# A change to a kernel

A Trainium2 kernel in raw Bass. Each change is traced through the code before it is run; then its result is given, and at the end why.

## The inputs

From the reference program:

~~~python
kernel_name = 'mk_flamingo_gated_d1_seqx_r2_c312c7'
~~~

The reference program's inputs, by name, type and shape:

~~~text
x: float32 [16, 224, 512]
ctx_1024: float32 [16, 750, 512]
g_xattn: float32 [1]
g_ffn: float32 [1]
L0_xattn_Wq: float32 [512, 512]
L0_xattn_Wk: float32 [512, 512]
L0_xattn_Wv: float32 [512, 512]
L0_xattn_Wo: float32 [512, 512]
L0_ffn_w1: float32 [8, 512, 2048]
L0_ffn_b1: float32 [8, 2048]
L0_ffn_w2: float32 [8, 2048, 512]
L0_ffn_b2: float32 [8, 512]
~~~

## The kernel

This version passes the check below. Parts that the changes do not touch are left out, as marked.

~~~python
from contextlib import ExitStack
import concourse.bass as bass
from concourse import mybir
F32 = mybir.dt.float32
F32R = mybir.dt.float32r
I32 = mybir.dt.int32
ALU = mybir.AluOpType
ACT = mybir.ActivationFunctionType
P = 128
HI, LO = 0, 1
TERMS = ((HI, HI), (HI, LO), (LO, HI))
RSQRT_SEED = float(0x5F3759DF)
EPS = 1e-5
def rsqrt_steps(nc, y, v, tmp, var):
    yield lambda: nc.vector.tensor_scalar(v, var, EPS, None, ALU.add)
    yield lambda: nc.vector.tensor_scalar(y.bitcast(I32), v.bitcast(I32), -0.5, RSQRT_SEED, ALU.mult, ALU.add)
    for _ in range(3):
        yield lambda: nc.vector.scalar_tensor_tensor(out=tmp, in0=y, scalar=-0.5, in1=y, op0=ALU.mult, op1=ALU.mult)
# ... lines 19 to 24 stand in the diff
    S = 3 * io["ctxT"].shape[3] // KT
    HEADS = 4
    HD = P // HEADS
    LT = L // 2
    SC = S // 3
    ST = S // 6
    STEPS = KT * 3
    SCALE = float(HD) ** -0.5
    E, C, _, _ = io["w1"].shape
    FC = 2 * P
# ... lines 35 to 70 stand in the diff
        if known(b, -1):
            return FILL_FIRST
        if known(b, 0):
            return FILL_0
# ... lines 75 to 81 stand in the diff
    def bank_of(b, kind, i):
        if known(b, 0):
# ... lines 84 to 87 left out
    def target(b, kind, i):
        return {"K": b + (i + AHEAD) // STEPS, "V": b + (i < 2), "Q": b + (i < KT), "T": b + 1}.get(kind, b - 1)
# ... lines 90 to 98 stand in the diff
        return (i + AHEAD) % STEPS
    def attends(b):
        return not isinstance(b, int) or 0 <= b < B
    def follows(b):
# ... lines 103 to 108 stand in the diff
        if not isinstance(value, int) or value > 0:
            eng.wait_ge(sem_, value)
    def alone(eng, sem_, value):
        at(eng, sem_, value)
        own(eng)
    def batches(eng, body):
        body(-1, -1, 1)
        body(0, 0, 0)
        body(1, 0, 1)
        for h in range(1, (B - 2) // 2):
            body(2 * h, h, 0)
            body(2 * h + 1, h, 1)
        body(B - 2, (B - 2) // 2, 0)
        body(B - 1, (B - 2) // 2, 1)
        body(B, B // 2, 0)
# ... lines 124 to 129 left out
    with ExitStack() as ctx:
        def sb(name, shape, dt=F32):
            return ctx.enter_context(nc.sbuf_tensor(name, shape, dt))
        def sem(name):
            return ctx.enter_context(nc.semaphore(name))
        scores_ps = ctx.enter_context(nc.psum_tensor("scores_ps", [P, HEADS, 512], F32))
        heads_ps = ctx.enter_context(nc.psum_tensor("heads_ps", [P, 512], F32))
# ... lines 137 to 141 left out
        q_stage = sb("q_stage", [P, 2, 2, L], F32R)
        k_st3 = sb("k_st3", [3 * HD, 3, HEADS, SC], F32R)
        q_st3 = sb("q_st3", [3 * HD, 2, HEADS, L], F32R)
        v_sb = sb("v_sb", [P, 8, D])
# ... lines 146 to 165 stand in the diff
        HALF = (KT // 2) * D
        probs_flat = probs[:].rearrange("p a h l -> p (a h l)")
# ... lines 168 to 186 left out
        xt = w["Q"][:].rearrange("p a t d -> p (a t d)")[:, 0:2 * KT * T].rearrange("p (a t l) -> p a t l", a=2, t=KT)
        xt_raw = [ctx_raw[:, r, 0:2 * T].rearrange("p (t l) -> p t l", t=2) for r in range(2)]
# ... lines 189 to 194 stand in the diff
        hid_ps = [fill_ps[:, 0, :], fill_ps[:, 1, :], fill_ps[:, 2, :], heads_ps[:]]
        def fill_bank(b, kind, i):
# ... lines 197 to 199 left out
        s_w_in = [sem(f"w_in{r}") for r in range(2 * len(w))]
        s_w_hi, s_w_lo = sem("w_hi"), sem("w_lo")
        s_ctx_in = [sem(f"ctx_in{r}") for r in range(2)]
        s_ctx_hi, s_ctx_lo = sem("ctx_hi_s"), sem("ctx_lo_s")
        s_x_in, s_xr_in, s_g_in, s_gate = sem("x_in"), sem("xr_in"), sem("g_in_s"), sem("gate_s")
# ... lines 205 to 217 stand in the diff
        s_k_st = [sem(f"k_stored{r}") for r in range(RING)]
        s_q_st = [sem(f"q_stored{mt}") for mt in range(KT)]
        s_scores, s_probs, s_av = sem("scores_full"), sem("probs_ready"), sem("av_done")
        s_o_hi, s_o_lo = sem("oT_hi"), sem("oT_lo")
        s_stat_st, s_x1T_st = sem("stat_stored"), sem("x1T_stored")
        s_norm_in, s_centred, s_normed = sem("norm_in"), sem("xt_centred"), sem("xt_normed")
        s_ew_in = {(m, r): sem(f"w{m}_in{r}") for m in (1, 2) for r in range(2)}
        s_ew_hi = {m: sem(f"w{m}_hi") for m in (1, 2)}
        s_ew_lo = {m: sem(f"w{m}_lo") for m in (1, 2)}
        s_xt_in, s_xt_hi, s_xt_lo = sem("xt_in"), sem("xt_hi"), sem("xt_lo")
        s_b1_in, s_b2_in, s_res_in = sem("b1_in"), sem("b2_in"), sem("res_in")
        s_hid_full, s_gelu, s_h_hi, s_h_lo = sem("hid_full"), sem("gelu_ready"), sem("hid_hi"), sem("hid_lo")
# ... lines 230 to 237 left out
        def _(sp):
            def load_ctx(n, h, par, c):
                alone(sp, s_ctx_lo, 3 * n + c - 1)
# ... lines 241 to 248 stand in the diff
                alone(sp, s_scores, STEPS * n + j - 2)
                for t, half in enumerate((HI, LO, HI)):
                    sp.dma_start(k_st3[t * HD:(t + 1) * HD, r].bitcast(F32),
                                 scr["k"][j % RING, half].rearrange("(j p) s -> p j s", p=HD)).then_inc(s_k_in[r], 16)
# ... lines 253 to 261 left out
            def body(b, h, par):
                nh, npar = (h, 1) if par == 0 else (h + 1, 0)
                for s in range(STEPS):
# ... lines 265 to 273 left out
                        expert_start()
                    if known(b, B - 1) and s == 5:
# ... lines 276 to 305 stand in the diff
                    alone(sp, s_x1T_st, 16 * NB)
                alone(sp, s_xt_lo, 2 * e)
# ... lines 308 to 314 left out
            def load_norm(e):
                if known(e, 0):
# ... lines 317 to 334 stand in the diff
                    alone(sp, s_av, STEPS * B)
                sp.dma_start(raw_of(e, 1, c), io["w1"][bass.ds(e, 1), c].rearrange("a p f -> p (a f)")
# ... lines 337 to 351 left out
            def expert(e):
                for c in range(C):
# ... lines 354 to 356 left out
                        load_w1(e, c)
# ... lines 358 to 363 stand in the diff
                    if c == 3 and not known(e, E - 1):
                        load_xt(e + 1)
                        load_norm(e + 1)
                    if c == 5:
# ... lines 368 to 371 left out
                        for i in range(NB):
                            sp.dma_start(resT[:, :, i * L:(i + 1) * L],
                                         scr["x1T"][bass.ds(e * NB + i, 1)].rearrange("b p t l -> p (b t) l")
                                         ).then_inc(s_res_in, 16)
# ... lines 376 to 382 stand in the diff
            load_w(4)
# ... lines 384 to 387 left out
            sp.dma_start(g_in[:, 0:1], io["g_xattn"].partition_broadcast(P)).then_inc(s_g_in, 16)
# ... lines 389 to 391 left out
            for dt in range(KT):
                sp.wait_ge(s_out, KT * (E - 1) + dt + 1)
                sp.dma_start(out[E - 1, :, dt, :], outT[:, dt, :]).then_inc(s_last_stored, 16)
            sp.wait_ge(s_last_stored, 16 * KT)
        @block.gpsimd
        def _(pool):
            nc.gpsimd.memset(ident[:], 0.0).then_inc(s_ident, 1)
# ... lines 399 to 404 stand in the diff
                at(pool, s_q_in[mt % 2], 16 * COPIES * (2 * n + mt // 2 - 1))
                own(pool)
                pool.dma_start(scr["q"][mt].rearrange("h p l -> p h l"), q_stage[:, mt % 2].bitcast(F32)
                               ).then_inc(s_q_st[mt], 16)
            def store_k(b, i):
                n, j = target(b, "K", i), step_of(i)
                alone(pool, done["K"], nth("K", b, i))
                at(pool, s_k_in[(j - RING) % 3], 16 * COPIES * (4 * n + (j - RING) // 3 + 1))
                own(pool)
# ... lines 414 to 438 stand in the diff
            for mt in range(KT):
                pool.wait_ge(s_q_st[mt], 16 * B)
            pool.wait_ge(s_stored, 16 * (E - 1))
        @block.tensor
        def _(pe):
            def three_terms(out_, lhsT, rhs, halves=None):
                for kt in range(KT):
                    if halves is not None and kt % (KT // 2) == 0:
                        pe.wait_ge(s_w_lo, halves + 2 * kt // KT + 1)
                    for t, (a, c) in enumerate(TERMS):
                        last = pe.matmul(out_, lhsT(kt, a), rhs(kt, c), start=(kt == 0 and t == 0),
                                         stop=(kt == KT - 1 and t == 2))
                return last
# ... lines 452 to 478 left out
            def heads(b, par, h):
# ... lines 480 to 482 left out
                for mt in (2 * h, 2 * h + 1):
                    cols = slice(mt % 2 * L, (mt % 2 + 1) * L)
                    for pair in range(3):
                        step = 3 * mt + pair
                        pe.wait_ge(s_probs, STEPS * b + step + 1)
                        for t in range(2):
                            for j in range(HEADS):
                                last = pe.matmul(heads_ps[j * HD:(j + 1) * HD, cols],
# ... lines 491 to 493 left out
                        last.then_inc(s_av, 1)
            def fill(b, kind, i):
                bank_free(b, kind, i)
                ps = fill_bank(b, kind, i)
                n = target(b, kind, i)
                if kind == "T":
# ... lines 500 to 506 stand in the diff
                    if mt == 0:
                        pe.wait_ge(s_ctx_lo, 3 * n + c + 1)
                    if known(b, -1) and step_of(i) == 0:
                        first = {"halves": 0}
                    last = three_terms(ps[:, 0:SC], lambda kt, a: w["K"][:, a, kt, mt * P:(mt + 1) * P],
                                       lambda kt, a: ctx_hl[:, c, a, kt, :], **first)
                elif kind == "V":
                    c, r = i % 6 // 2, i % 2
                    first = {}
                    if r == 0:
                        pe.wait_ge(s_ctx_lo, 3 * n + c + 1)
                    if known(b, -1):
                        first = {"halves": 4}
                    last = three_terms(ps[0:ST, :], lambda kt, a: ctx_hl[:, c, a, kt, r * ST:(r + 1) * ST],
                                       lambda kt, a: w["V"][:, a, kt, :], **first)
                elif kind == "Q":
                    if i == 0 and known(b, -1):
                        pe.wait_ge(done["T"], 2)
                    elif i == 0:
                        pe.wait_ge(s_x_lo, n)
                    first = {}
                    if known(b, -1) and i == 0:
# ... lines 529 to 548 stand in the diff
                    if attends(b):
                        scores(b, s)
                    if s == 0 and follows(b):
                        heads(b - 1, 1 - par, 1)
# ... lines 553 to 569 stand in the diff
            def hidden(e, c, k, halves=(0, 1)):
                slot = c % 2
                if 0 not in halves:
                    hidden_half(e, c, k, 1)
                    return
                if k == 0:
                    pe.wait_ge(s_ew_lo[1], C * e + c + 1)
                    if c == 0:
                        pe.wait_ge(s_xt_lo, 2 * (e + 1))
                bank = 2 * (c % 2) + k
                if known(e, 0) and bank == 3 and c == 1:
                    pe.wait_ge(s_o_lo, 2 * B)
                elif known(e, 0) and c < 2:
                    kind, i = [(kind, i) for _, kind, i in fills(B - 1) if bank_of(B - 1, kind, i) == bank][-1]
                    pe.wait_ge(done[kind], nth(kind, B - 1, i))
                at(pe, s_gelu, 2 * (C * e + c - 2) + k + 1)
                for half in halves:
                    hidden_half(e, c, k, half)
            def hidden_half(e, c, k, half):
                slot, bank = c % 2, 2 * (c % 2) + k
                for kt in range(half * KT // 2, (half + 1) * KT // 2):
                    for t, (a, d) in enumerate(TERMS):
                        last = pe.matmul(hid_ps[bank][:, 0:T], w1[:, slot, a, kt, k * P:(k + 1) * P], xt[:, d, kt, :],
                                         start=(kt == 0 and t == 0), stop=(kt == KT - 1 and t == 2))
                if half == 1:
                    last.then_inc(s_hid_full, 1)
            def y(e, c):
                slot = c % 2
                pe.wait_ge(s_ew_lo[2], C * e + c + 1)
                pe.wait_ge(s_h_lo, C * e + c + 1)
                if c == 0:
# ... lines 601 to 608 stand in the diff
                            last = pe.matmul(y_ps[:, dt, 0:T], w2[:, slot, a, k, dt * P:(dt + 1) * P],
                                             hid_hl[:, slot, d, k, :], start=(c == 0 and k == 0 and t == 0),
                                             stop=(c == C - 1 and k == 1 and t == 2))
                    last.then_inc(s_y, 1)
# ... lines 613 to 624 left out
        def _(act):
# ... lines 626 to 647 left out
            def leave(b, kind, i):
# ... lines 649 to 651 left out
                ps = fill_bank(b, kind, i)
                n = target(b, kind, i)
                if kind == "T":
                    nc.scalar.copy(xnT[:, HI, :, i * LT:(i + 1) * LT],
                                   ps[:, 0:KT * LT].rearrange("p (t l) -> p t l", l=LT)).then_inc(hi["T"], 1)
                elif kind == "K":
                    j = step_of(i)
                    at(act, s_k_st[(j - 3) % RING], 16 * (2 * n + (j - 3) // RING + 1))
                    nc.scalar.copy(k_stage[:, j % 3, HI, :], ps[:, 0:SC]).then_inc(hi["K"], 1)
# ... lines 661 to 681 stand in the diff
                nc.scalar.copy(v_sb[0:ST, v_place(1 - par if i < 2 else par, i % 6), :], fill_bank(b, "V", i)[0:ST, :]).then_inc(done["V"], 1)
            def body(b, h, par):
                nh, npar = (h, 1) if par == 0 else (h + 1, 0)
# ... lines 685 to 690 stand in the diff
                        o_hi(b, 0)
                    for kind, i in fills_at(b, s):
                        if kind == "V":
# ... lines 694 to 704 stand in the diff
                            ctx_hi(0, 0, 0, CTX_HI[s])
                        if s == 11:
                            act.wait_ge(s_g_in, 32)
                            nc.scalar.activation(gate[:], g_in[:], ACT.Tanh).then_inc(s_gate, 1)
# ... lines 709 to 721 left out
                        e_hi(0, 2, 0)
# ... lines 723 to 728 stand in the diff
                    act.wait_ge(full["Q"], 4 * B)
                for half in range(2):
                    act.wait_ge(s_normed, 2 * e + half + 1)
                    nc.scalar.copy(xt[:, HI, 2 * half:2 * half + 2, :], xt_raw[half]).then_inc(s_xt_hi, 1)
            def e_hi(e, m, c):
                slot = c % 2
# ... lines 735 to 771 left out
        def _(dve):
            def ctx_lo(n, par, c):
                dve.wait_ge(s_ctx_hi, 3 * n + c + 1)
                nc.vector.tensor_tensor(ctx_chunk(c, LO), ctx_raw[:, chunk_place(par, c)], ctx_chunk(c, HI).bitcast(F32),
                                        ALU.subtract).then_inc(s_ctx_lo, 1)
            def w_lo(n):
                dve.wait_ge(s_w_hi, n + 1)
# ... lines 779 to 824 stand in the diff
                bc = [x_mr[:, m, :].unsqueeze(1).broadcast_to([P, KT, L]) for m in range(2)]
                nc.vector.tensor_tensor(x_t, x_t, bc[0], ALU.subtract).then_inc(s_x_cent, 1)
                dve.wait_ge(s_x_cent, n)
                nc.vector.tensor_tensor(x_t, x_t, bc[1], ALU.mult).then_inc(s_x_norm, 1)
# ... lines 829 to 835 left out
            def leave(b, kind, i):
# ... lines 837 to 848 left out
                elif kind == "Q":
                    nc.vector.tensor_tensor(q_stage[:, i % 2, LO, :], ps[:, 0:L], q_stage[:, i % 2, HI, :].bitcast(F32),
                                            ALU.subtract).then_inc(done["Q"], 1)
                elif kind == "O":
                    dve.wait_ge(full["O"], nth("O", b, i))
                    if i == 0:
# ... lines 855 to 863 stand in the diff
                    if s == 0 and follows(b):
# ... lines 865 to 869 left out
                    if known(b, -1):
                        for n in W_LO.get(s, ()):
                            w_lo(n)
                        if s in CTX_LO:
# ... lines 874 to 891 stand in the diff
                            normalise(0)
# ... lines 893 to 901 left out
                        e_lo(0, 2, 0)
# ... lines 903 to 908 stand in the diff
                    nc.vector.tensor_tensor(xt[:, LO, 2 * half:2 * half + 2, :], xt_raw[half],
                                            xt[:, HI, 2 * half:2 * half + 2, :].bitcast(F32), ALU.subtract
                                            ).then_inc(s_xt_lo, 1)
            def e_lo(e, m, c):
                slot = c % 2
# ... lines 914 to 917 left out
            def split_hidden(e, c):
                slot = c % 2
# ... lines 920 to 954 left out
            def expert(e):
                first = known(e, 0)
# ... lines 957 to 960 left out
                for c in range(2 if first else 0, C):
                    if c + 1 < C:
# ... lines 963 to 968 stand in the diff
                        add_bias(e)
# ... lines 970 to 976 left out
def build(nc, io, out):
    B, L, D = io["x"].shape
    S = 3 * io["ctxT"].shape[3] * 128 // D
    scr = {
# ... lines 981 to 987 stand in the diff
           L0_ffn_w2, L0_ffn_b2):
# ... lines 989 to 992 left out
    E, F = L0_ffn_b1.shape
    D = L0_ffn_b2.shape[1]
    B, S, _ = ctx_1024.shape
# ... lines 996 to 1013 left out
    arrays, io = {}, {}
# ... lines 1015 to 1017 left out
        io[name] = nc.dram_tensor(f"{name}_in", a.shape, mb.dt.from_np(a.dtype), kind="ExternalInput").ap()
# ... lines 1019 to 1023 left out
~~~

## The check

Each version is built for the chip and then run in the instruction-level simulator with its race detector on. The run must end, and the outputs must be finite and agree with the reference within bounds. A version can fail by a data race, a semaphore race, a deadlock, NaN or inf, wrong values, a read of memory that it has not written, or a refusal by the build. The simulator fills memory that was never written with NaN and refuses most reads of bytes that still belong to an earlier tile.

## Change 1, to the kernel above

~~~diff
--- before.py
+++ after.py
@@ -19,6 +19,8 @@
         yield lambda: nc.vector.tensor_tensor(tmp, tmp, v, ALU.mult)
         yield lambda: nc.vector.scalar_tensor_tensor(out=y, in0=tmp, scalar=1.5, in1=y, op0=ALU.add, op1=ALU.mult)
 RSQRT_STEPS = 11
+FOLD_STEPS = 6
+MOMENT_STEPS = 3
 def flamingo_block(nc, io, scr, out):
     B, L, D = io["x"].shape
     KT = D // P
@@ -35,36 +37,39 @@
     T = B * L // E
     NB = T // L
     COPIES = 3
+    TB = 32
+    LB = L // TB
     AHEAD = 6
     RING = 6
     VISIT = STEPS // 2
     assert L == 2 * LT and S == 6 * ST and LT <= P and ST <= P and 2 * L <= 512
     assert T == NB * L and NB == 2 and KT == 4 and T <= 512 and C % 2 == 0 and C >= 4 and E >= 3
-    assert B >= 8 and B % 4 == 0 and STEPS == 12
-    FILL = [(1, "K", 0), (1, "O", 0), (2, "K", 1), (2, "O", 1), (3, "K", 2), (3, "V", 2), (3, "U", 0), (3, "U", 1),
+    assert B >= 8 and B % 4 == 0 and STEPS == 12 and L == TB * LB and 4 * LB <= TB
+    FILL = [(1, "K", 0), (1, "O", 0), (2, "K", 1), (2, "O", 1), (3, "K", 2), (3, "V", 2),
             (4, "K", 3), (4, "V", 3), (5, "V", 4), (5, "V", 5), (6, "K", 4), (7, "K", 5), (7, "K", 6), (7, "Q", 0),
-            (8, "K", 7), (8, "V", 0), (9, "K", 8), (9, "K", 9), (9, "S", 0), (9, "Q", 1), (10, "K", 10), (10, "V", 1),
+            (8, "K", 7), (8, "V", 0), (9, "K", 8), (9, "K", 9), (9, "Q", 1), (10, "K", 10), (10, "V", 1),
             (11, "K", 11), (11, "Q", 2), (11, "Q", 3)]
     FILL_FIRST = [(0, "K", 6), (1, "T", 0), (1, "T", 1), (2, "Q", 0), (3, "Q", 1), (4, "K", 7), (5, "K", 8), (6, "K", 9),
-                  (7, "V", 0), (8, "K", 10), (9, "K", 11), (9, "Q", 2), (9, "Q", 3),
-                  (9, "S", 1)]
+                  (7, "V", 0), (8, "K", 10), (9, "K", 11), (9, "Q", 2), (9, "Q", 3)]
     FILL_0 = [(0, "V", 7), (1, "K", 0), (1, "K", 1), (2, "V", 2), (3, "K", 2), (3, "V", 3), (4, "K", 3),
               (4, "V", 4), (5, "V", 5)] + [f for f in FILL if f[0] > 5]
     FILL_LAST = [(0, "K", 0), (0, "K", 1), (1, "K", 2), (1, "O", 0), (2, "K", 3), (2, "V", 2), (3, "O", 1),
-                 (3, "V", 3), (4, "V", 4), (5, "V", 5), (6, "K", 4), (7, "K", 5), (8, "U", 0), (9, "U", 1), (9, "S", 0)]
+                 (3, "V", 3), (4, "V", 4), (5, "V", 5), (6, "K", 4), (7, "K", 5)]
     K_FIRST = {i: n + 1 for n, i in enumerate(i for _, k, i in FILL_FIRST if k == "K")}
     BANK = {(k, i): g % 3 for g, (_, k, i) in enumerate(FILL)}
     BANK_FIRST = {(k, i): g % 3 for g, (_, k, i) in enumerate(FILL_FIRST)}
     BANK_0 = {(k, i): g % 3 for g, (_, k, i) in enumerate(FILL_0)}
-    BANK_BESIDE = {(k, i): g % 3 for g, (_, k, i) in enumerate(FILL_LAST)} | {("K", 4): 2, ("K", 5): 2, ("S", 0): 2, ("U", 0): 2, ("U", 1): 2}
-    BANK_LAST = {("O", 0): 0, ("O", 1): 1, ("U", 0): 2, ("U", 1): 3, ("S", 0): 0}
+    BANK_BESIDE = {(k, i): g % 3 for g, (_, k, i) in enumerate(FILL_LAST)} | {("K", 4): 2, ("K", 5): 2}
+    BANK_LAST = {("O", 0): 0, ("O", 1): 1}
     W_HI = {3: (4, 5), 5: (6, 7)}
     W_LO = {0: (2,), 1: (3,), 3: (4, 5), 5: (6, 7)}
     TURNS = {("T", 0): 24, ("Q", 0): 15}
     CTX_HI = {1: 2}
     CTX_LO = {1: 1, 2: 2}
     CTX_SPLITS = {5: 0, 6: 1, 7: 2}
-    HIDDEN_AT = {7: [(0, 0, 0)], 8: [(0, 0, 1)], 9: [(0, 1, 0)], 10: [(0, 1, 1)], 11: [(1, 0, 0), (1, 0, 1)]}
+    FOLD_AT = {-1: {7: (0,)}, 0: {6: (0,)}, B - 2: {3: (1,)}, B - 1: {4: (1,)}, B: {10: (1,)}}
+    FOLD_USUAL = {3: (1,), 4: (0,)}
+    HIDDEN_AT = {7: [(0, 0, 0)], 8: [(0, 0, 1)], 9: [(0, 1, 0)], 10: [(0, 1, 1)], 12: [(1, 0, 0), (1, 0, 1)]}
     def known(b, value):
         return isinstance(b, int) and b == value
     def fills(b):
@@ -75,7 +80,7 @@
         if known(b, B - 1):
             return FILL_LAST
         if known(b, B):
-            return [f for f in FILL if f[1] in "OU"] + [(11, "S", 0)]
+            return [f for f in FILL if f[1] == "O"]
         return FILL
     def fills_at(b, s):
         return [(k, i) for t, k, i in fills(b) if t == s]
@@ -90,9 +95,7 @@
     def nth(kind, b, i):
         if kind == "K":
             return K_FIRST[i] if known(b, -1) else STEPS * b + AHEAD + i + 1
-        if kind == "S":
-            return 1 if i == 1 else b + 2
-        return {"V": 6, "Q": KT, "T": 2, "O": 2, "U": 2}[kind] * target(b, kind, i) + tile_of(kind, i) + 1
+        return {"V": 6, "Q": KT, "T": 2, "O": 2}[kind] * target(b, kind, i) + tile_of(kind, i) + 1
     def tile_of(kind, i):
         return i % KT if kind == "Q" else i % 6 if kind == "V" else i
     def step_of(i):
@@ -103,6 +106,12 @@
         return not isinstance(b, int) or b > 0
     def prepares(b, ahead=1):
         return not isinstance(b, int) or b + ahead < B
+    def folds_at(b, s):
+        return FOLD_AT.get(b, FOLD_USUAL).get(s, ())
+    def whiches(b):
+        return [w for s in range(STEPS) for w in folds_at(b, s)]
+    def nth_fold(b, which):
+        return sum(len(whiches(n)) for n in range(-1, b)) + whiches(b).index(which) + 1
     def own(eng):
         eng.nop(nofuse=True)
     def at(eng, sem_, value):
@@ -146,20 +155,25 @@
         probs = sb("probs", [P, VISIT, HEADS, 2 * L])
         x_raw = sb("x_raw", [P, 2 * D])
         x_mr = sb("x_mr", [P, 2, L])
-        x_res = sb("x_res", [LT, 2, D])
-        x1 = x_res
+        x_res = sb("x_res", [P, KT, L])
+        x1T = x_res[:]
         x_t = x_raw[:, 0:KT * L].rearrange("p (t l) -> p t l", t=KT)
-        x1T = x_t
+        x_rows = x_raw[0:LT, 0:2 * D].rearrange("p (t d) -> p t d", t=2)
         xnT = sb("xnT", [P, 2, KT, L], F32R)
         oT = sb("oT", [P, 2, KT, L], F32R)
         ident = sb("ident", [P, P])
         g_in = sb("g_in", [P, 2])
         gate = sb("gate", [P, 2])
-        stats = sb("stats", [LT, 2, 2, 6])
-        mv = sb("mv", [LT, 2, 2, 2])
-        st_row = sb("st_row", [8, LT])
-        nv = sb("nv", [LT, 2, 2])
-        ntmp = sb("ntmp", [LT, 2, 2])
+        stats = sb("stats", [LT, 2, 6])
+        mv = sb("mv", [LT, 2, 2])
+        part = sb("part", [P, 2, 2, LB])
+        gath = sb("gath", [TB, P // TB, 2 * 2 * LB])
+        tot = sb("tot", [TB, 2, 2, LB])
+        st_col = sb("st_col", [TB, TB])
+        st_row = sb("st_row", [TB, TB])
+        nv = sb("nv", [LT, 2, LB])
+        ntmp = sb("ntmp", [LT, 2, LB])
+        st4 = st_col[:, 0:4 * LB].rearrange("p (w m k) -> p w m k", w=2, m=2)
         b1 = sb("b1_sb", [P, 2 * C])
         b2 = sb("b2_sb", [P, KT])
         gb2 = sb("gb2", [P, KT])
@@ -189,6 +203,9 @@
         hid = q_stage[:].rearrange("p r h l -> p (r h l)").rearrange("p (k l) -> p k l", k=2).bitcast(F32)
         hid_hl = ctx_hl[:].rearrange("p c a t s -> p (c a t s)")[:, 0:8 * T].rearrange("p (s a k l) -> p s a k l", s=2, a=2, k=2)
         norm = xnT[:].rearrange("p a t l -> p (a t l)")[:, 0:2 * T].rearrange("p (a l) -> p a l", a=2).bitcast(F32)
+        q_flat = q_stage[:].rearrange("p r h l -> p (r h) l").bitcast(F32)
+        def fold_in(b):
+            return x_t if known(b, B) else q_flat
         outT = probs_flat[:, 0:KT * T].rearrange("p (t l) -> p t l", t=KT)
         resT = probs_flat[:, SLOT:SLOT + KT * T].rearrange("p (t l) -> p t l", t=KT)
         y_ps = scores_ps
@@ -205,13 +222,14 @@
         s_ident = sem("ident_s")
         s_xn = sem("xn_ready")
         s_x1 = sem("x1_ready")
-        s_bn, s_aggr = [sem("bn_x"), sem("bn_x1")], [sem("aggr_x"), sem("aggr_x1")]
-        s_rsqrt, s_mv0 = sem("rsqrt_step"), sem("mv_cleared")
+        s_bn, s_aggr, s_rsqrt = sem("bn_x"), sem("aggr_x"), sem("rsqrt_step")
+        s_sq, s_fold, s_part_st, s_gath_in = sem("squares"), sem("fold_step"), sem("part_stored"), sem("gath_in")
+        s_tot, s_mom, s_stat, s_clear = sem("totals"), sem("moment_step"), sem("stat_rows"), sem("cleared")
         s_xT_in, s_mr_in, s_x_cent, s_x_norm = sem("xT_in"), sem("x_mr_in"), sem("x_centred"), sem("x_normed")
         s_x_hi, s_x_lo = sem("xnT_hi"), sem("xnT_lo")
-        full = {k: sem(f"full_{k}") for k in "TKVQOUS"}
+        full = {k: sem(f"full_{k}") for k in "TKVQO"}
         hi = {k: sem(f"hi_{k}") for k in "TKQ"}
-        done = {k: sem(f"done_{k}") for k in "TKVQUS"}
+        done = {k: sem(f"done_{k}") for k in "TKVQ"}
         done["O"] = s_x1
         s_k_in = [sem(f"k_in{r}") for r in range(3)]
         s_q_in = [sem(f"q_in{r}") for r in range(2)]
@@ -241,8 +259,6 @@
                 place = chunk_place(par, c)
                 sp.dma_start(ctx_raw[:, place], io["ctxT"][bass.ds(n, 1), c].rearrange("a p s -> p (a s)")
                              ).then_inc(s_ctx_in[place], 16)
-            def load_x(dst, b, s):
-                sp.dma_start(dst, io["x"][bass.ds(b, 1)].rearrange("a (t p) d -> p (a t) d", p=LT)).then_inc(s, 16)
             def gather_k(n, j):
                 r = j % 3
                 alone(sp, s_k_st[j % RING], 16 * (2 * n + j // RING + 1))
@@ -276,30 +292,35 @@
                         load_w1(0, 1)
                     if attends(b) and prepares(b) and s in (1, 2, 6):
                         load_ctx(b + 1, nh, npar, {1: 0, 2: 1, 6: 2}[s])
-                    if known(b, -1) and s == 4:
-                        alone(sp, full["T"], 2)
-                        load_x(x_res[:], 1, s_x_in)
-                    if s == 4 and attends(b) and prepares(b, 2):
-                        alone(sp, full["U"], 2 * b)
-                        alone(sp, s_bn[1], 2 * b)
-                        alone(sp, s_bn[0], 2 * (b + 2))
-                        load_x(x_res[:], b + 2, s_x_in)
+                    if s == {-1: 4, 0: 5}.get(b, 2) and prepares(b, 2):
+                        load_xT(b + 2)
+                    if s == {-1: 10, 0: 8}.get(b, 7) and not known(b, B):
+                        load_sums(b)
                     if s == (11 if known(b, B - 1) else 7) and attends(b):
-                        alone(sp, full["U"], 2 * b)
-                        alone(sp, s_bn[1], 2 * b)
-                        if prepares(b, 2):
-                            alone(sp, s_bn[0], 2 * (b + 3))
-                        load_x(x_res[:], b, s_xr_in)
-                    if s == 11 and prepares(b, 2):
-                        load_xT(b + 2)
+                        load_residual(b)
+                    if s == 2 and known(b, 0):
+                        load_mr(1)
+                    if s == 11 and not known(b, -1) and prepares(b, 2):
+                        load_mr(b + 2)
             def load_xT(n):
+                if n == 1:
+                    alone(sp, full["T"], 2)
                 alone(sp, s_x_lo, n - 1)
-                alone(sp, s_x1T_st, 16 * (n - 2))
                 sp.dma_start(x_t, io["xT"][bass.ds(n, 1)].rearrange("a p t l -> p (a t) l")).then_inc(s_xT_in, 16)
+            def load_mr(n):
+                alone(sp, s_x_norm, n - 1)
                 alone(sp, s_stat_st, 16 * n)
                 for m in range(2):
-                    sp.dma_start(x_mr[:, m, :], scr["stat"][m, bass.ds(n * L, L)].partition_broadcast(P)
-                                 ).then_inc(s_mr_in, 16)
+                    sp.dma_start(x_mr[:, m, :], scr["stat"][n, m * L:(m + 1) * L].partition_broadcast(P)).then_inc(s_mr_in, 16)
+            def load_residual(b):
+                alone(sp, s_x1T_st, 16 * b)
+                if b > 0:
+                    alone(sp, s_fold, FOLD_STEPS * nth_fold(b, 1))
+                sp.dma_start(x_res[:], io["xT"][b]).then_inc(s_xr_in, 16)
+            def load_sums(b):
+                alone(sp, s_part_st, 16 * (b + 2))
+                alone(sp, s_tot, b + 1)
+                sp.dma_start(gath[:], scr["part"].rearrange("(g i) c -> i g c", i=TB)).then_inc(s_gath_in, 16)
             def load_xt(e):
                 if known(e, 0):
                     alone(sp, s_ctx_lo, 3 * B)
@@ -317,18 +338,19 @@
                     alone(sp, full["Q"], KT * B)
                     alone(sp, s_stat_st, 16 * (NB + 2))
                 if known(e, 1):
+                    alone(sp, s_stat_st, 16 * B)
+                if known(e, E - 1):
                     alone(sp, s_stat_st, 16 * (B + 2))
                 alone(sp, s_normed, 2 * e)
                 for m in range(2):
                     for i in range(NB):
                         sp.dma_start(norm[:, m, i * L:(i + 1) * L],
-                                     scr["stat"][2 + m, bass.ds((e * NB + i + 3) * L, L)].partition_broadcast(P)
+                                     scr["stat"][bass.ds(e * NB + i + 3, 1), (2 + m) * L:(3 + m) * L].partition_broadcast(P)
                                      ).then_inc(s_norm_in, 16)
             def load_w1(e, c):
                 alone(sp, s_ew_lo[1], C * e + c - 1)
                 if known(e, 0) and c == 0:
                     alone(sp, s_x_lo, B - 1)
-                    alone(sp, s_x1T_st, 16 * (B - 2))
                 if known(e, 0) and c == 1:
                     alone(sp, s_xt_lo, 2)
                 if known(e, 0) and c > 1:
@@ -358,6 +380,8 @@
                     if c == 0 and not known(e, 0):
                         load_b1(e)
                     load_w2(e, c)
+                    if known(e, 0) and c == 2:
+                        load_sums(B)
                     if c == 2:
                         alone(sp, s_gb2, e)
                         sp.dma_start(b2[:], io["b2"][bass.ds(e, 1)].rearrange("a p f -> p (a f)")).then_inc(s_b2_in, 16)
@@ -376,7 +400,7 @@
             load_ctx(0, 0, 0, 0)
             load_w(0)
             load_w(1)
-            load_x(x_res[:], 0, s_x_in)
+            sp.dma_start(x_rows, io["x"][0].rearrange("(t p) d -> p t d", p=LT)).then_inc(s_x_in, 16)
             load_w(2)
             load_w(3)
             load_ctx(0, 0, 0, 1)
@@ -399,6 +423,8 @@
             pool.wait_ge(s_ident, 1)
             nc.gpsimd.affine_select(out=ident[:], in_=ident[:], compare_op=ALU.not_equal, fill=1.0, base=0,
                                     pattern=[[-1, P]], channel_multiplier=1).then_inc(s_ident, 1)
+            nc.gpsimd.memset(part[:], 0.0).then_inc(s_clear, 1)
+            nc.gpsimd.memset(st_col[:], 0.0).then_inc(s_clear, 1)
             def store_q(b, i):
                 n, mt = target(b, "Q", i), i % KT
                 alone(pool, done["Q"], nth("Q", b, i))
@@ -414,25 +440,38 @@
                 pool.dma_start(scr["k"][j % RING].rearrange("h p s -> p h s"), k_stage[:, j % 3].bitcast(F32)
                                ).then_inc(s_k_st[j % RING], 16)
             def body(b, h, par):
-                for _, kind, i in fills(b):
-                    if kind == "K":
-                        store_k(b, i)
-                    if kind == "Q":
-                        store_q(b, i)
-                    if (kind, i) == ("U", 1):
-                        alone(pool, done["U"], 2 * b)
-                        pool.dma_start(scr["x1T"][bass.ds(b - 1, 1)].rearrange("a p t l -> p (a t) l"), x1T
-                                       ).then_inc(s_x1T_st, 16)
-                    if kind == "S":
-                        alone(pool, done["S"], nth("S", b, i))
-                        slot = 1 if i == 1 else b + 2
-                        pool.dma_start(scr["stat"][:, bass.ds(slot * L, L)].rearrange("m (t p) -> m t p", p=LT), st_row[:]
-                                       ).then_inc(s_stat_st, 16)
+                if known(b, 0):
+                    store_stats(-1)
+                for s in range(STEPS):
+                    for kind, i in fills_at(b, s):
+                        if kind == "K":
+                            store_k(b, i)
+                        if kind == "Q":
+                            store_q(b, i)
+                        if (kind, i) == ("O", 1):
+                            alone(pool, s_x1, 2 * b)
+                            pool.dma_start(scr["x1T"][b - 1], x1T).then_inc(s_x1T_st, 16)
+                    if whiches(b) and s == max(FOLD_AT.get(b, FOLD_USUAL)):
+                        store_sums(b)
+                    if s == (9 if known(b, 0) else 8) and attends(b):
+                        store_stats(b)
+            def store_sums(b):
+                alone(pool, s_fold, FOLD_STEPS * nth_fold(b, whiches(b)[-1]))
+                if b > -1:
+                    alone(pool, s_gath_in, 16 * (b + 1))
+                pool.dma_start(scr["part"], part[:].rearrange("p w h k -> p (w h k)")).then_inc(s_part_st, 16)
+            def store_stats(b):
+                alone(pool, s_stat, b + 2)
+                pool.dma_start(scr["stat"][b + 2].rearrange("(c i) -> c i", i=TB), st_row[:]).then_inc(s_stat_st, 16)
             batches(pool, body)
+            store_stats(B)
+            batches(pool, body)
+            pool.nop(nofuse=True)
             with pool.Fori(0, E - 1) as e:
                 alone(pool, s_out, KT * e + KT)
                 pool.dma_start(out[bass.ds(e, 1)].rearrange("a p t l -> p (a t) l"), outT).then_inc(s_stored, 16)
             pool.wait_ge(s_stat_st, 16 * (B + 2))
+            pool.wait_ge(s_part_st, 16 * (B + 2))
             pool.wait_ge(s_x1T_st, 16 * B)
             for r in range(RING):
                 pool.wait_ge(s_k_st[r], 16 * 2 * B)
@@ -500,7 +539,7 @@
                     if i == 0:
                         pe.wait_ge(s_xn, n + 1)
                     for kt in range(KT):
-                        last = pe.transpose(ps[:, kt * LT:(kt + 1) * LT], x_res[:, i, kt * P:(kt + 1) * P], ident[0:LT, 0:LT])
+                        last = pe.transpose(ps[:, kt * LT:(kt + 1) * LT], x_rows[:, i, kt * P:(kt + 1) * P], ident[0:LT, 0:LT])
                 elif kind == "K":
                     c, mt = step_of(i) % 3, step_of(i) // 3
                     first = {}
@@ -529,20 +568,15 @@
                         first = {"halves": 2}
                     last = three_terms(ps[:, 0:L], lambda kt, a: w["Q"][:, a, kt, i % KT * P:(i % KT + 1) * P],
                                        lambda kt, a: xnT[:, a, kt, :], **first)
-                elif kind == "O":
+                else:
                     if i == 0:
                         pe.wait_ge(s_o_lo, 2 * b)
                         if known(b, 1):
                             pe.wait_ge(s_w_lo, 8)
-                    last = three_terms(ps[0:LT, :], lambda kt, a: oT[:, a, kt, i * LT:(i + 1) * LT],
-                                       lambda kt, a: w["O"][:, a, kt, :])
-                elif kind == "S":
-                    pe.wait_ge(s_rsqrt, RSQRT_STEPS * (nth("S", b, i) + 1))
-                    last = pe.transpose(ps[0:8, 0:LT], mv[:].rearrange("p w m t -> p (w m t)"), ident[0:LT, 0:LT])
-                else:
-                    pe.wait_ge(s_x1, 2 * (b - 1) + i + 1)
-                    for kt in range(KT):
-                        last = pe.transpose(ps[:, kt * LT:(kt + 1) * LT], x1[:, i, kt * P:(kt + 1) * P], ident[0:LT, 0:LT])
+                    for half in range(2):
+                        dt = 2 * i + half
+                        last = three_terms(ps[:, half * L:(half + 1) * L],
+                                           lambda kt, a: w["O"][:, a, kt, dt * P:(dt + 1) * P], lambda kt, a: oT[:, a, kt, :])
                 last.then_inc(full[kind], 1)
             def body(b, h, par):
                 for s in range(STEPS):
@@ -553,17 +587,16 @@
                     if s == VISIT and attends(b):
                         heads(b, par, 0)
                     for kind, i in fills_at(b, s):
-                        if known(b, B) and (kind, i) == ("U", 0):
-                            hidden(0, 1, 1)
-                        if known(b, B) and kind == "S":
-                            hidden(0, 2, 0)
-                            hidden(0, 2, 1)
                         if known(b, -1) and (kind, i) in TURNS:
                             turns(TURNS[kind, i])
                         fill(b, kind, i)
                     if known(b, B - 1) or known(b, B) and s == 0:
                         for c, k, half in HIDDEN_AT.get(s + STEPS * (b - B + 1), ()):
                             hidden(0, c, k, (half,))
+                    if known(b, B) and s == 3:
+                        hidden(0, 1, 1)
+                        hidden(0, 2, 0)
+                        hidden(0, 2, 1)
             def turns(n):
                 for _ in range(n):
                     pe.transpose(heads_ps[:, 0:P], ident[:], ident[:])
@@ -601,8 +634,6 @@
                     at(pe, s_out, KT * e)
                     if known(e, 0):
                         pe.wait_ge(s_x1, 2 * B)
-                        pe.wait_ge(done["U"], 2 * B)
-                        pe.wait_ge(done["S"], B + 2)
                 for dt in range(KT):
                     for k in range(2):
                         for t, (a, d) in enumerate(TERMS):
@@ -661,21 +692,27 @@
                 elif kind == "Q":
                     mt = i % KT
                     at(act, s_q_st[(mt - 2) % KT], 16 * (n + mt // 2))
+                    if i == (2 if known(b, -1) else 0) and whiches(b):
+                        act.wait_ge(s_fold, FOLD_STEPS * nth_fold(b, whiches(b)[-1]))
                     nc.scalar.copy(q_stage[:, i % 2, HI, :], ps[:, 0:L]).then_inc(hi["Q"], 1)
-                elif kind == "S":
-                    at(act, s_stat_st, 16 * (nth("S", b, i) - 1))
-                    nc.scalar.copy(st_row[:], ps[0:8, 0:LT]).then_inc(done["S"], 1)
-                elif kind == "V":
+                else:
                     raise AssertionError("values leave by leave_v")
+            def square(b, which):
+                k = nth_fold(b, which)
+                if which == 0:
+                    act.wait_ge(s_xT_in, 16 * (b + 2))
                 else:
-                    if i == 0:
-                        at(act, s_x1T_st, 16 * (b - 1))
-                        if attends(b):
-                            act.wait_ge(s_x_lo, b + 1 if prepares(b) else B - 1)
-                        if known(b, B - 1):
-                            act.wait_ge(s_ew_lo[1], 1)
-                    nc.scalar.copy(x1T[:, :, i * LT:(i + 1) * LT],
-                                   ps[:, 0:KT * LT].rearrange("p (t l) -> p t l", l=LT)).then_inc(done["U"], 1)
+                    act.wait_ge(s_x1, 2 * b)
+                if known(b, B):
+                    act.wait_ge(s_ew_lo[1], 1)
+                elif known(b, -1):
+                    for mt in range(2):
+                        act.wait_ge(s_q_st[mt], 16)
+                else:
+                    for mt in range(KT):
+                        act.wait_ge(s_q_st[mt], 16 * (b + 1))
+                at(act, s_fold, FOLD_STEPS * (k - 1))
+                nc.scalar.activation(fold_in(b), x_t if which == 0 else x1T, ACT.Square).then_inc(s_sq, 1)
             def leave_v(b, par, i):
                 act.wait_ge(full["V"], nth("V", b, i))
                 at(act, s_av, STEPS * b)
@@ -685,6 +722,9 @@
                 for s in range(STEPS):
                     if attends(b):
                         sigmoid(b, s)
+                    if attends(b):
+                        for which in folds_at(b, s):
+                            square(b, which)
                     if s == 0 and follows(b):
                         o_hi(b - 1, 1)
                     if s == VISIT and attends(b):
@@ -694,11 +734,13 @@
                             leave_v(b, par, i)
                         else:
                             leave(b, kind, i)
-                    if s == 1 and attends(b) and prepares(b):
+                    if s == (4 if known(b, 0) else 1) and attends(b) and prepares(b):
                         act.wait_ge(s_x_norm, b + 1)
                         act.wait_ge(full["Q"], KT * (b + 1))
                         nc.scalar.copy(xnT[:, HI], x_t).then_inc(s_x_hi, 1)
                     if known(b, -1):
+                        for which in folds_at(b, s):
+                            square(b, which)
                         for n in W_HI.get(s, ()):
                             w_hi(n)
                         if s in CTX_HI:
@@ -723,6 +765,7 @@
                     if known(b, B) and s == 10:
                         e_hi(0, 2, 1)
                         gelu(0, 1)
+                        square(B, 1)
             def xt_hi(e):
                 at(act, s_hid_full, 2 * C * e)
                 if known(e, 0):
@@ -779,46 +822,69 @@
                 part = w["KQVO"[n // 2]][:, :, (n % 2) * KT // 2:(n % 2 + 1) * KT // 2, :]
                 nc.vector.tensor_tensor(part[:, LO], w_raw_3d[n], part[:, HI].bitcast(F32),
                                         ALU.subtract).then_inc(s_w_lo, 1)
-            def bn(which, n, src):
+            def rsqrt(done_, k, var, y, tmp):
+                for i, step in enumerate(rsqrt_steps(nc, var, y, tmp, var)):
+                    step().then_inc(done_, 1)
+                    dve.wait_ge(done_, k + i + 1)
+            def ln_first():
+                dve.wait_ge(s_x_in, 16)
                 for t in range(2):
-                    nc.vector.bn_stats(stats[:, which, t, :], src[:, t, :]).then_inc(s_bn[which], 1)
-            def aggr(which, n):
-                dve.wait_ge(s_bn[which], 2 * (n + 1))
+                    nc.vector.bn_stats(stats[:, t, :], x_rows[:, t, :]).then_inc(s_bn, 1)
+                dve.wait_ge(s_bn, 2)
                 for t in range(2):
                     own(dve)
-                    nc.vector.bn_aggr(mv[:, which, :, t], stats[:, which, t, :]).then_inc(s_aggr[which], 1)
-            def rsqrt(k, *aggregated):
-                for which, n in aggregated:
-                    dve.wait_ge(s_aggr[which], 2 * (n + 1))
-                var = mv[:, :, 1, :]
-                for i, step in enumerate(rsqrt_steps(nc, var, nv[:], ntmp[:], var)):
-                    step().then_inc(s_rsqrt, 1)
-                    dve.wait_ge(s_rsqrt, RSQRT_STEPS * k + i + 1)
-            def ln_first():
-                dve.wait_ge(s_x_in, 16)
-                bn(0, 0, x_res[:])
-                nc.vector.memset(mv[:], 0.0).then_inc(s_mv0, 1)
-                dve.wait_ge(s_mv0, 1)
-                aggr(0, 0)
-                rsqrt(0, (0, 0))
+                    nc.vector.bn_aggr(mv[:, :, t], stats[:, t, :]).then_inc(s_aggr, 1)
+                dve.wait_ge(s_aggr, 2)
+                rsqrt(s_rsqrt, 0, mv[:, 1, :], nv[:, 0, 0:2], ntmp[:, 0, 0:2])
                 for t in range(2):
-                    last = nc.vector.tensor_scalar(x_res[:, t, :], x_res[:, t, :], mv[:, 0, 0, t:t + 1],
-                                                   mv[:, 0, 1, t:t + 1], ALU.subtract, ALU.mult)
+                    last = nc.vector.tensor_scalar(x_rows[:, t, :], x_rows[:, t, :], mv[:, 0, t:t + 1],
+                                                   mv[:, 1, t:t + 1], ALU.subtract, ALU.mult)
                 last.then_inc(s_xn, 1)
-            def bn_x(n):
-                dve.wait_ge(s_x_in, 16 * (n + 1))
-                bn(0, n, x_res[:])
-            def bn_x1(b):
-                dve.wait_ge(s_x1, 2 * b)
-                bn(1, b - 1, x1)
-            def moments(b, i=0):
-                k = nth("S", b, i)
-                at(dve, full["S"], k - 1)
-                new = [(0, b + 2)] if prepares(b, 2) else []
-                new += [(1, b - 1)] if follows(b) else []
-                for which, n in new:
-                    aggr(which, n)
-                rsqrt(k, *new)
+            def fold(b, which):
+                k = FOLD_STEPS * (nth_fold(b, which) - 1)
+                src = x_t if which == 0 else x1T
+                t = fold_in(b)
+                pair = t.rearrange("p (w h) l -> p w h l", h=2)
+                if known(b, -1):
+                    dve.wait_ge(s_clear, 2)
+                dve.wait_ge(s_sq, nth_fold(b, which))
+                nc.vector.tensor_tensor(t[:, 0:2], t[:, 0:2], t[:, 2:4], ALU.add).then_inc(s_fold, 1)
+                dve.wait_ge(s_fold, k + 1)
+                nc.vector.tensor_tensor(t[:, 2:4], src[:, 0:2], src[:, 2:4], ALU.add).then_inc(s_fold, 1)
+                dve.wait_ge(s_fold, k + 2)
+                nc.vector.tensor_tensor(pair[:, :, 0], pair[:, :, 0], pair[:, :, 1], ALU.add).then_inc(s_fold, 1)
+                dve.wait_ge(s_fold, k + 3)
+                for h in range(2):
+                    nc.vector.transpose(pair[:, h, 1], pair[:, h, 0]).then_inc(s_fold, 1)
+                if b > -1:
+                    dve.wait_ge(s_part_st, 16 * (b + 1))
+                dve.wait_ge(s_fold, k + 5)
+                nc.vector.tensor_reduce(part[:, which], pair[:, :, 1].rearrange("p w (k i) -> p w k i", i=TB),
+                                        axis=mybir.AxisListType.X, op=ALU.add).then_inc(s_fold, 1)
+            def moments(b):
+                k = b + 1
+                lo, n = min(whiches(b)), len(whiches(b))
+                ws = slice(lo, lo + n)
+                mean, var = st4[:, ws, 0], st4[:, ws, 1]
+                tmp = ntmp[0:TB, ws]
+                dve.wait_ge(s_gath_in, 16 * (b + 2))
+                at(dve, s_stat, k)
+                nc.vector.tensor_reduce(tot[:].rearrange("p w h k -> p (w h k)")[:, 2 * LB * lo:2 * LB * (lo + n)],
+                                        gath[:, :, 2 * LB * lo:2 * LB * (lo + n)].rearrange("p g c -> p c g"),
+                                        axis=mybir.AxisListType.X, op=ALU.add).then_inc(s_tot, 1)
+                dve.wait_ge(s_tot, k + 1)
+                m = MOMENT_STEPS * k
+                nc.vector.tensor_scalar(mean, tot[:, ws, 1], 1.0 / D, None, ALU.mult).then_inc(s_mom, 1)
+                dve.wait_ge(s_mom, m + 1)
+                nc.vector.tensor_tensor(tmp, mean, mean, ALU.mult).then_inc(s_mom, 1)
+                dve.wait_ge(s_mom, m + 2)
+                nc.vector.scalar_tensor_tensor(out=var, in0=tot[:, ws, 0], scalar=1.0 / D, in1=tmp, op0=ALU.mult,
+                                               op1=ALU.subtract).then_inc(s_mom, 1)
+                dve.wait_ge(s_mom, m + 3)
+                rsqrt(s_rsqrt, RSQRT_STEPS * (k + 1), var, nv[0:TB, ws], tmp)
+                if k > 0:
+                    dve.wait_ge(s_stat_st, 16 * k)
+                nc.vector.transpose(st_row[:], st_col[:]).then_inc(s_stat, 1)
             def x_norm(n):
                 dve.wait_ge(s_xT_in, 16 * n)
                 dve.wait_ge(s_mr_in, 32 * n)
@@ -855,9 +921,10 @@
                         dve.wait_ge(s_xr_in, 16 * b)
                         if known(b, 1):
                             dve.wait_ge(s_gate, 1)
-                        at(dve, full["U"], 2 * (b - 1))
-                    nc.vector.scalar_tensor_tensor(out=x1[:, i, :], in0=ps[0:LT, :], scalar=gate[0:LT, 0:1],
-                                                   in1=x_res[:, i, :], op0=ALU.mult, op1=ALU.add).then_inc(s_x1, 1)
+                    tiles = slice(2 * i, 2 * i + 2)
+                    nc.vector.scalar_tensor_tensor(out=x1T[:, tiles], in0=ps[:, 0:2 * L].rearrange("p (t l) -> p t l", l=L),
+                                                   scalar=gate[:, 0:1], in1=x_res[:, tiles], op0=ALU.mult,
+                                                   op1=ALU.add).then_inc(s_x1, 1)
             def body(b, h, par):
                 nh, npar = (h, 1) if par == 0 else (h + 1, 0)
                 for s in range(STEPS):
@@ -874,18 +941,16 @@
                             ctx_lo(0, 0, CTX_LO[s])
                     elif s in CTX_SPLITS and attends(b) and prepares(b):
                         ctx_lo(b + 1, npar, CTX_SPLITS[s])
-                    if known(b, -1) and s == 8:
-                        bn_x(1)
-                        moments(b, 1)
-                    if s == (6 if known(b, B - 1) else 3) and follows(b):
-                        bn_x1(b)
-                    if s == 6 and attends(b) and prepares(b, 2):
-                        bn_x(b + 2)
-                    if s == 0 and attends(b) and prepares(b):
+                    if not known(b, B):
+                        for which in folds_at(b, s):
+                            fold(b, which)
+                    if known(b, 0) and s == 0:
+                        moments(-1)
+                    if s == (3 if known(b, 0) else 0) and attends(b) and prepares(b):
                         x_norm(b + 1)
-                    if s == 1 and attends(b) and prepares(b):
+                    if s == (4 if known(b, 0) else 1) and attends(b) and prepares(b):
                         x_lo(b + 1)
-                    if s == (6 if known(b, B - 1) else 7) and (attends(b) or known(b, B)):
+                    if s == (9 if known(b, 0) else 8) and attends(b):
                         moments(b)
                     if known(b, B - 1):
                         if s == 2:
@@ -903,6 +968,7 @@
                     if known(b, B) and s == 10:
                         e_lo(0, 2, 1)
                         split_hidden(0, 1)
+                        fold(B, 1)
             def xt_lo(e):
                 for half in range(2):
                     dve.wait_ge(s_xt_hi, 2 * e + half + 1)
@@ -963,6 +1029,8 @@
                         e_lo(e, 1, c + 1)
                     e_lo(e, 2, c)
                     split_hidden(e, c)
+                    if first and c == 3:
+                        moments(B)
                     if c == 5 and not known(e, E - 1):
                         normalise(e + 1)
                     if c == 6:
@@ -981,7 +1049,8 @@
         "k": nc.dram_tensor("k_scr", (6, 2, 128, S // 3), F32).ap(),
         "q": nc.dram_tensor("q_scr", (4, 2, 128, L), F32).ap(),
         "x1T": nc.dram_tensor("x1T_scr", (B, 128, D // 128, L), F32).ap(),
-        "stat": nc.dram_tensor("stat_scr", (4, (B + 3) * L), F32).ap(),
+        "part": nc.dram_tensor("part_scr", (128, 4 * (L // 32)), F32).ap(),
+        "stat": nc.dram_tensor("stat_scr", (B + 3, 32 * 32), F32).ap(),
     }
     flamingo_block(nc, io, scr, out)
 def kernel(x, ctx_1024, g_xattn, g_ffn, L0_xattn_Wq, L0_xattn_Wk, L0_xattn_Wv, L0_xattn_Wo, L0_ffn_w1, L0_ffn_b1,
~~~

### Trace

1. Hunks in order.
- Constants: FOLD_STEPS=6, MOMENT_STEPS=3, TB=32, LB=L/32. Fill lists lose "U" and "S"; the bank maps follow. FOLD_AT, FOLD_USUAL and the helpers `whiches`, `nth_fold` are new.
- SBUF: x_res becomes [P,KT,L] with x1T on it; x_rows sits on x_raw; part, gath, tot, st_col and a new st_row; `fold_in` over q_stage or x_t.
- Semaphores: s_sq, s_fold, s_part_st, s_gath_in, s_tot, s_mom, s_stat, s_clear.
- SP: load_xT, load_mr, load_residual, load_sums; load_norm reads the new "stat" layout.
- Pool: two memsets; body walks steps; store_sums and store_stats; after `batches(pool, body)` come `store_stats(B)`, a second `batches(pool, body)` and a nop.
- PE: "O" now makes transposed output; "S" and "U" go; the hidden order in batch B moves.
- ACT: `square`, and a fold wait in Q's leave. DVE: ln_first, fold, moments.
- DRAM: "part" is new, "stat" is (B+3, 1024).

2. Fold counts. `nth_fold` gives 1 for (-1,0) and 2 for (0,0). For b=1, `whiches` is [1,0], so (1,1)=3 and (1,0)=4. The last trips are (B-2,1), (B-1,1) and (B,1). Each fold makes 1+1+1+2+1 = 6 increments, equal to FOLD_STEPS, and the waits k+1, k+2, k+3, k+5 match. This closes.

3. Can the start-up deadlock? In batch -1, SP issues load_xT(1) at s=4 after full["T"]≥2. ACT squares at s=7 after s_xT_in≥16 and s_q_st[0], s_q_st[1]≥16; pool stored Q0 and Q1 at s=2 and 3. DVE folds at s=7, pool's store_sums(-1) waits s_fold≥6, and SP's load_sums(-1) at s=10 waits s_part_st≥16. DVE's `moments(-1)` at b=0, s=0 waits s_gath_in≥16. Pool's store_stats(-1) waits s_stat≥1. SP's load_mr(1) at b=0, s=2 waits s_stat_st≥16. DVE's x_norm(1) at s=3 follows. SP's load_xT(2) at s=5 waits s_x_lo≥1, which x_lo(1) at s=4 gives. No cycle appears here.

4. Middle trip, b=2. "O" tiles at s=1 and 2 raise s_x1 to 4. Pool stores x1T after `alone(pool, s_x1, 2 * b)`. ACT squares x1T at s=3 into q_flat after s_q_st[mt]≥48, so the third stores of q_stage have drained. Q0 at s=7 waits for both folds before rewriting q_stage. SP's load_residual(2) waits s_x1T_st≥32 and the fold of (2,1) before rewriting x_res. These accesses are ordered.

5. Operands. `nc.vector.transpose(pair[:, h, 1], pair[:, h, 0])` has L=32·LB columns and 128 partitions, whole 32×32 blocks. st_col and st_row are 32×32. The memsets of part and st_col are waited by `dve.wait_ge(s_clear, 2)` in the first fold, ahead of everything DVE does with them. ntmp[0:TB, ws] and tot[:, ws, m] both start at partition 0. No mismatch shows.

6. Batch B. square(B,1) follows s_x1≥2B and writes fold_in(B)=x_t after s_ew_lo[1]≥1. Whether a later load uses that raw slot depends on `raw_of`, whose lines are left out. store_sums(B) follows the fold at s=10, load_sums(B) is in expert 0 at c=2, and moments(B) is in expert 0 at c=3. So pool's store_stats(B), which waits s_stat≥B+2, runs only once expert 0 has reached c=3.

7. Now the pool tail: `batches(pool, body)`, `store_stats(B)`, `batches(pool, body)`. The loop in `batches` is a Python one, so the second call emits every body again, b=-1 to B. Does any wait in it hold? Each wait carries the same target as in the first pass: done["K"]≥nth, s_q_in, s_x1≥2b, s_fold, s_gath_in≥16(b+1), s_stat≥b+2. All these counters are already at or past those values. So the second pass does not hang; it issues every store again with nothing holding it.

8. What do the repeated stores touch? First, `store_q(-1, 0)` reads `q_stage[:, 0]`. The view `hid = q_stage[:]...` shows that the expert phase uses q_stage for hidden values; ACT's gelu and DVE's split_hidden work on it for each chunk. The store waits only on done["Q"] and s_q_in, both long met, and no printed gelu-side wait names the second increment of s_q_st. The gelu lines are left out, but no wait before this store refers to the expert phase beyond s_stat=B+2. This read has no printed ordering against expert 0's later chunks.

9. Second, `pool.dma_start(scr["x1T"][b - 1], x1T)` runs again for b=1..B. It copies the final x1T, which holds batch B-1, over every row of scr["x1T"]. SP reads `scr["x1T"][bass.ds(e * NB + i, 1)]` into resT for the experts' residual. The write has no wait on those reads, and the reads of experts 0 and 1 have no wait that identifies the rewrite. This is an unordered DRAM write and read, and the data differs too.

10. Third, the repeated K stores. Second-pass body(-1) writes scr["k"][0..5] (K 6 to 11, j=0..5). Body(0) writes the same slots again. In the first pass the s_k_in wait separated reuses; now it is already satisfied. The Trainium skill's page on DMA says that two DMAs through the same engine or queue are not ordered except by a completion semaphore. Repeated writes to one slot of scr["k"], scr["part"] and scr["stat"] are thus in flight together.

11. Does a semaphore race come first? Second-pass store_stats(-1) could add to the s_stat_st count while the store of B is in flight. Step 8 arises from the first stores of the second pass. The closing pool waits (16(B+2), 16B, 32B) can be met by surplus increments, later.

12. Ranking. The repeated pass is certain on every schedule and gives unordered accesses at once: q_stage against hid, duplicate DRAM writes, scr["x1T"] against the residual loads. Wrong residuals would follow, but the race detector should meet the unordered accesses while the run goes on. The forecast is a data race, with a semaphore race and wrong values behind it.

Verdict before the run: it fails with a data race (chance of passing: 3 in 100).

### Result

The version failed with a data race.

~~~text
RaceCondition: Single-core race (core 0)
READ(q_stage) without proper synchronization with prior op WRITE(q_stage) which is Activation instruction #703, but this READ is only synchronized with Activation instructions through #700. The current op is SDMA packets on SWDGE queue 0 (qPoolDynamic) engines 0,1,2,3,4,5,6,7,8,9,10,11,12,13,14,15 (#309 on engine 0).
Prior Instruction I-19097 : ACT Activation wait:S[hid_full]>=9 out=[dt.float32@q_stage_set:[[896, 128], [1, 448]]] in=[dt.float32@fill_ps_set:[[1536, 128], [1, 448]], dt.float32@b1_sb_set+8:[[16, 128], [1, 1]], 1, 0] func=ActivationFunctionType.Gelu_apprx_tanh  update:S[gelu_ready]++1
Current Instruction I-4222 :  PL DMACopy out=[dt.float32@q_scr_set:[[224, 128], [28672, 2], [1, 224]]] in=[dt.float32@q_stage_set:[[896, 128], [224, 2], [1, 224]]] queue=qPoolDynamic mode=Copy oob_is_err=True cce_op=AluOpType.bypass single_packet=False ant_dge_precooked=False  update:S[q_stored0]+=16
~~~

## Trying a fix

Step 8 found this fault: the pool DMACopy that raises q_stored0 is `store_q(-1, 0)` from the second `batches(pool, body)`. The prior write, Activation #703 behind hid_full>=9, is a GELU into `hid`, which lies on q_stage. The surplus pass must go.

~~~diff
--- before.py
+++ after.py
@@ -466,5 +466,4 @@
             batches(pool, body)
             store_stats(B)
-            batches(pool, body)
             pool.nop(nofuse=True)
             with pool.Fori(0, E - 1) as e:
~~~

Each batch's stores are now issued once, and `store_stats(B)` still follows them, so no pool read of q_stage comes in the expert phase. The closing counts, 16(B+2) for s_stat_st and s_part_st and 16B for s_x1T_st, equal one pass. The remaining nop touches no memory. The risk is a second fault in the new folds or in batch B's use of x_raw, whose slot map is left out; the printed waits there look complete. Chance of passing: 88 in 100.

The patched version passed the check.

The run confirms that the check passes once the surplus pass is gone; the patched version was not run on a chip. The patch cures the fault: the unguarded stores are no longer issued, no order is added, and the folds and the new statistics path stay. No overlap or part of the change's purpose is given up. The kept nop touches no memory, and the printed lines show no other place to mend.

## Why change 1 failed

A wait for at least a count orders a store after the increments that the count names, and after nothing later. The repeated pass waits for counts of the first pass, so its `store_q(-1, 0)` was not ordered against the GELU's later write to q_stage. Before the change each Q store was issued once, and ACT's next HI copy into that half of q_stage waited for its `s_q_st`.

A chip would be harmed too: the repeated x1T stores can overwrite `scr["x1T"]` rows that later experts load into `resT`.

The trace in hindsight. The forecast of the trace was right. Steps 7 and 8 decided it: satisfied waits, then q_stage read against the gelu's writes. The message settles step 8's doubt about the left-out gelu lines.

Step 10 is wrong to list `scr["stat"]`: the second pass writes each row once, and `moments(B)` waits for `s_stat_st` 16(B+1), so the first pass's writes to those rows have landed. Step 8 is loose on `s_q_in`: for `store_q(-1, 0)` its target is negative, so `at` emits no wait and only done["Q"] is waited on.

Step 6 rested on the left-out `raw_of`; the patched version passed with batch B's fold unchanged. Step 9's x1T overwrite and step 11's surplus increments were not run to a report; the patched version has neither, because the repeated pass is gone.

To carry over. When a block of DMA stores is issued a second time in a kernel whose semaphores only grow, check each wait in it against the count already reached, and check which later phase has taken over each source buffer.
